# Initial credits on the cross-engine semaphores of the three adjacency passes, with every wait threshold shifted to match

A Trainium2 kernel in raw Bass, reviewed for correctness before it was run.

## The reference

~~~python
import numpy as np
import jax
import jax.numpy as jnp
def _softmax(x, axis=-1):
    return jax.nn.softmax(x, axis=axis)
def _gelu(x):
    return jax.nn.gelu(x, approximate=True)
def _silu(x):
    return jax.nn.silu(x)
def _sigmoid(x):
    return jax.nn.sigmoid(x)
def _layernorm(x, axis=-1, eps=1e-5):
    m = jnp.mean(x, axis=axis, keepdims=True)
    v = jnp.var(x, axis=axis, keepdims=True)
    return (x - m) / jnp.sqrt(v + eps)
def _scatter_add(tgt, idx, src, axis=0):
    return tgt.at[idx].add(src)
def _segment_sum(src, seg, n):
    return jax.ops.segment_sum(src, seg, n)
kernel_name = 'mk_adj_preln_d2_adj_64_ec429f'
def setup_inputs(seed: int = 0):
    np.random.seed(seed)
    _w = jnp.asarray
    def _rec_inputs():
        import jax
        import jax.numpy as jnp
        _gk = jax.random.key(seed)
        x = -0.001547 + 1.001 * jax.random.normal(jax.random.fold_in(_gk, 1), (8192, 64), jnp.float32)
        _a = jax.random.bernoulli(jax.random.fold_in(_gk, 2), 0.000976562, (8192, 8192))
        _a = jnp.logical_or(_a, jnp.swapaxes(_a, -1, -2))
        _a = jnp.logical_or(_a, jnp.eye(8192, dtype=bool))
        adj = _a.astype(jnp.int32)
        return x, adj
    x, adj = _rec_inputs()
    def _L0_gnn_setup():
        import jax, jax.numpy as jnp
        import numpy as np
        N = 4096
        C = 64
        GDEP = 2
        HID = 32
        ALPHA = 0.2
        NEG_INF = jnp.float32(-9000000000000000.0)
        def _gat_layer(h, adj_mask, W_l, lw, lb, a):
            Wh = h @ W_l
            L1, L2 = (lw[:C], lw[C:])
            u = Wh @ L1 @ a
            v = Wh @ L2 @ a
            c = lb @ a
            e = jax.nn.leaky_relu(u + v.T + c, negative_slope=ALPHA)
            scores = jnp.where(adj_mask, e, NEG_INF)
            att = jax.nn.softmax(scores, axis=1)
            return jax.nn.elu(att @ Wh)
        key = jax.random.key(seed)
        ks = jax.random.split(key, 8)
        x = jax.random.normal(ks[0], (N, C), jnp.float32)
        adj = jax.random.randint(ks[1], (N, N), 0, 2, jnp.int32)
        W = jax.random.normal(ks[2], (GDEP, C, C), jnp.float32) / np.sqrt(C)
        lin_w = jax.random.normal(ks[3], (GDEP, 2 * C, HID), jnp.float32) / np.sqrt(2 * C)
        lin_b = jnp.zeros((GDEP, HID), jnp.float32)
        attn = jax.random.normal(ks[4], (GDEP, HID, 1), jnp.float32) / np.sqrt(HID)
        mlp_w = jax.random.normal(ks[5], ((GDEP + 1) * C, C), jnp.float32) / np.sqrt((GDEP + 1) * C)
        mlp_b = jnp.zeros((C,), jnp.float32)
        return dict(x=x, adj=adj, W=W, lin_w=lin_w, lin_b=lin_b, attn=attn, mlp_w=mlp_w, mlp_b=mlp_b)
    _L0_gnn_all = _L0_gnn_setup()
    _L0_gnn_in = {k: v for k, v in _L0_gnn_all.items() if k in ('W', 'lin_w', 'lin_b', 'attn', 'mlp_w', 'mlp_b', )}
    del _L0_gnn_all
    def _L1_gnn_setup():
        import jax, jax.numpy as jnp
        import numpy as np
        N = 20000
        F = 64
        O = 64
        key = jax.random.key(seed)
        k1, k2, k3 = jax.random.split(key, 3)
        x = jax.random.normal(k1, (N, F), dtype=jnp.float32)
        adj = jax.random.randint(k2, (N, N), 0, 2, dtype=jnp.int32)
        stdv = float(np.sqrt(6.0 / (2 * F + O)))
        weight = jax.random.uniform(k3, (2 * F, O), dtype=jnp.float32, minval=-stdv, maxval=stdv)
        bias = jnp.zeros((O,), dtype=jnp.float32)
        return {'x': x, 'adj': adj, 'weight': weight, 'bias': bias}
    _L1_gnn_all = _L1_gnn_setup()
    _L1_gnn_in = {k: v for k, v in _L1_gnn_all.items() if k in ('weight', 'bias', )}
    del _L1_gnn_all
    return {
        "x": x,
        "adj": adj,
        "L0_gnn_W": _L0_gnn_in["W"],
        "L0_gnn_lin_w": _L0_gnn_in["lin_w"],
        "L0_gnn_lin_b": _L0_gnn_in["lin_b"],
        "L0_gnn_attn": _L0_gnn_in["attn"],
        "L0_gnn_mlp_w": _L0_gnn_in["mlp_w"],
        "L0_gnn_mlp_b": _L0_gnn_in["mlp_b"],
        "L1_gnn_weight": _L1_gnn_in["weight"],
        "L1_gnn_bias": _L1_gnn_in["bias"],
    }
def reference(x, adj, L0_gnn_W, L0_gnn_lin_w, L0_gnn_lin_b, L0_gnn_attn, L0_gnn_mlp_w, L0_gnn_mlp_b, L1_gnn_weight, L1_gnn_bias):
    import jax
    import jax.numpy as jnp
    def _L0_gnn_ref(x, adj, W, lin_w, lin_b, attn, mlp_w, mlp_b):
        import jax, jax.numpy as jnp
        import numpy as np
        N = 4096
        C = 64
        GDEP = 2
        HID = 32
        ALPHA = 0.2
        NEG_INF = jnp.float32(-9000000000000000.0)
        def _gat_layer(h, adj_mask, W_l, lw, lb, a):
            Wh = h @ W_l
            L1, L2 = (lw[:C], lw[C:])
            u = Wh @ L1 @ a
            v = Wh @ L2 @ a
            c = lb @ a
            e = jax.nn.leaky_relu(u + v.T + c, negative_slope=ALPHA)
            scores = jnp.where(adj_mask, e, NEG_INF)
            att = jax.nn.softmax(scores, axis=1)
            return jax.nn.elu(att @ Wh)
        mask = adj > 0
        h = x
        outs = [h]
        for i in range(GDEP):
            h = ALPHA * x + (1.0 - ALPHA) * _gat_layer(h, mask, W[i], lin_w[i], lin_b[i], attn[i])
            outs.append(h)
        ho = jnp.concatenate(outs, axis=-1)
        return ho @ mlp_w + mlp_b
    def _L1_gnn_ref(x, adj, weight, bias):
        import jax, jax.numpy as jnp
        import numpy as np
        N = 20000
        F = 64
        O = 64
        a = (adj == 1).astype(x.dtype)
        deg = jnp.sum(a, axis=1, keepdims=True)
        x1 = a @ x / deg
        n_x = jnp.concatenate([x1, x], axis=1)
        return n_x @ weight + bias
    h = jnp.maximum(_layernorm(x, axis=-1), 0.0)
    x = x + _L0_gnn_ref(h, adj, L0_gnn_W, L0_gnn_lin_w, L0_gnn_lin_b, L0_gnn_attn, L0_gnn_mlp_w, L0_gnn_mlp_b)
    h = jnp.maximum(_layernorm(x, axis=-1), 0.0)
    x = x + _L1_gnn_ref(h, adj, L1_gnn_weight, L1_gnn_bias)
    return x
_drawn_inputs = setup_inputs
def setup_inputs(seed=0):
    import zlib
    import numpy as np
    out = dict(_drawn_inputs(seed))
    spreads = {'L0_gnn_lin_b': (0.0, 0.8), 'L0_gnn_mlp_b': (0.0, 0.1), 'L1_gnn_bias': (0.0, 0.1)}
    factors = {'L0_gnn_lin_w': 3.44, 'L0_gnn_attn': 3.469}
    for name, (base, spread) in spreads.items():
        noise = np.random.default_rng([zlib.crc32(name.encode()), seed]).standard_normal(out[name].shape)
        drawn = base * np.exp(spread * noise) if base else spread * noise
        out[name] = jnp.asarray(drawn.astype(out[name].dtype))
    for name, factor in factors.items():
        out[name] = (out[name] * factor).astype(out[name].dtype)
    return out
~~~

## The kernel before

This version passed the check below.

Parts that the change does not touch are left out, as marked.

~~~python
import concourse.bass as bass
from concourse import mybir
from contextlib import ExitStack
FP32 = mybir.dt.float32
BF16 = mybir.dt.bfloat16
FP16 = mybir.dt.float16
FP8 = mybir.dt.float8e4
I32 = mybir.dt.int32
U32 = mybir.dt.uint32
U8 = mybir.dt.uint8
I8 = mybir.dt.int8
ALU = mybir.AluOpType
ACT = mybir.ActivationFunctionType
AX = mybir.AxisListType
RMAX = bass.bass_isa.ReduceOp.max
P = 128
N = 8192
C = 64
CE = C + 1
HID = 32
T = N // P
ALPHA = 0.2
EPS = 1e-5
SHIFT = 60.0
CHJ = 1024
NCH = N // CHJ
QC = CHJ // 256
TC = CHJ // P
RG1 = 512
IT1 = RG1 // P
NG1 = N // RG1
RG2 = 1024
IT2 = RG2 // P
NG2 = N // RG2
CB = CHJ * RG1 // P
WC = 3 * CE
ONE = 0x38383838
FSC = 4096.0
class Chain:
    def __init__(self, eng, sem, base=0):
        self.eng, self.sem, self.base, self.k = eng, sem, base, 0
    def step(self, ins):
        self.k += 1
        ins.then_inc(self.sem, 1)
        wait_apart(self.eng, self.sem, self.base + self.k)
def wait_apart(eng, sem, value):
    eng.wait_ge(sem, value)
    eng.nop(nofuse=True)
def gnn_program(nc, x, adj, w, lin_w, lin_b, attn, mlp_w, mlp_b, w1, bias1, out):
    ctx = ExitStack()
    with ctx:
        def sb(name, shape, dt):
            return ctx.enter_context(nc.sbuf_tensor(name, shape, dt))
        def sem(name):
            return ctx.enter_context(nc.semaphore(name))
        codes_d = nc.dram_tensor("codes_d", (NG1, NCH, P, CB), U8).ap()
        h0_d = nc.dram_tensor("h0_d", (P, T * C), FP32).ap()
        xres_d = nc.dram_tensor("xres_d", (P, T * C), FP32).ap()
        urow = sb("urow", [P, N], FP32)
        wsplit = sb("wsplit", [P, T, 2 * WC], BF16)
        hw = sb("hw", [P, T, CE], FP32)
        vu = sb("vu", [P, T, 2], FP32)
        negv = sb("negv", [P, T], FP32)
        rowf = sb("rowf", [P, T, 2], FP32)
        expv = sb("expv", [P, T, 2], FP32)
        meanw = sb("meanw", [P, CE], FP32)
        sm = sb("sm", [P, 8 * T], FP32)
        rsum = sb("rsum", [P, IT2, 2, CE], FP32)
        pa = sb("pa", [P, IT2, CE], FP32)
        pb = sb("pb", [P, IT2, CE], FP32)
        nonb = sb("nonb", [P, IT2], FP32)
        identf = sb("identf", [P, P], FP32)
        identb = sb("identb", [P, P], BF16)
        zeros = sb("zeros", [P, 512], BF16)
        onesf = sb("onesf", [P, P], FP32)
        waug = sb("waug", [C, 3, C + 2 + C], FP32)
        wub = sb("wub", [C, 2, P], FP32)
        wt = sb("wt", [C, 2, C], FP32)
        lwt = sb("lwt", [HID, 2, 2 * C], FP32)
        att = sb("att", [HID, 2], FP32)
        lb = sb("lb", [HID, 2], FP32)
        lbb = sb("lbb", [HID, 2, P], FP32)
        la = sb("la", [C, 2, 2], FP32)
# ... lines 84 to 90 left out
        KB = 1024
        bank = [ctx.enter_context(nc.psum_tensor(f"bank{i}", [P, 512], FP32)) for i in range(8)]
# ... lines 93 to 103 left out
        def pairs(ap):
            return ap.rearrange("p (q b) c -> p q (b c)", b=2)
        def layer_norm(dve, act, name, dst):
            s_c, s_cen, s_sq, s_rv, s_sd, s_h = (sem(f"{name}_{x}") for x in
                                                 ("chain", "centred", "squares", "recip", "root", "done"))
            mean, var = sm[:, 0:T], sm[:, T:2 * T]
# ... lines 110 to 112 left out
            def on_vector(dve):
# ... lines 114 to 123 left out
                nc.vector.tensor_scalar(dst, cen, 0.0, None, ALU.max).then_inc(s_h, 1)
            def on_scalar(act):
                act.wait_ge(s_cen, 1)
                nc.scalar.activation(sqr, cen, ACT.Square).then_inc(s_sq, 1)
                act.wait_ge(s_rv, 1)
                nc.scalar.activation(root, rec, ACT.Sqrt).then_inc(s_sd, 1)
            return on_vector, on_scalar, s_h
        x_in = sem("x_loaded")
        wts = sem("weights_loaded")
        const = sem("constants_made")
        la_p, la_s, wa_p, wa_s = sem("lin_attn_product"), sem("lin_attn_copied"), sem("w_attn_product"), sem("w_attn_copied")
        lbs, h0_st, prep = sem("bias_spread"), sem("h0_stored"), sem("x_bias_chain")
        ln0_v, ln0_s, ln0_done = layer_norm(None, None, "ln0", hw[:, :, 0:C])
        NW = 16
        with nc.Block() as block:
# ... lines 139 to 154 left out
            NWT = 16 * 11
            @block.gpsimd
            def _(pool):
                nc.gpsimd.memset(identf[:, :], 0.0).then_inc(const, 1)
                nc.gpsimd.memset(zeros[:, :], 0.0).then_inc(const, 1)
                nc.gpsimd.memset(onesf[:, :], 1.0).then_inc(const, 1)
                pool.wait_ge(const, 3)
                nc.gpsimd.affine_select(out=identf[:, :], in_=identf[:, :], compare_op=ALU.not_equal, fill=1.0,
                                        base=0, pattern=[[-1, P]], channel_multiplier=1).then_inc(const, 1)
                pool.wait_ge(const, 4)
                nc.gpsimd.tensor_copy(identb[:, :], identf[:, :]).then_inc(const, 1)
            @block.scalar
            def _(act):
                ln0_s(act)
            @block.vector
            def _(dve):
# ... lines 171 to 183 left out
            @block.tensor
            def _(pe):
                pe.wait_ge(wts, NWT)
                for l in range(2):
                    for k in range(2):
                        last = nc.tensor.matmul(bank[0][0:C, 2 * l + k:2 * l + k + 1],
                                                lwt[:, l, C * (1 - k):C * (2 - k)], att[:, l:l + 1], start=True, stop=True)
                last.then_inc(la_p, 1)
                pe.wait_ge(la_s, 1)
                for l in range(2):
                    nc.tensor.matmul(bank[1][0:C, 2 * l:2 * l + 2], wt[:, l, :], la[:, l, :], start=True, stop=True)
                pe.wait_ge(lbs, 1)
                for l in range(2):
                    last = nc.tensor.matmul(bank[2][:, l:l + 1], lbb[:, l, :], att[:, l:l + 1], start=True, stop=True)
                last.then_inc(wa_p, 1)
        def boundary(l):
            s = lambda n: sem(f"b{l}_{n}")
            loaded, negp, expd, h_ready = s("loaded"), s("neg_part"), s("exp_done"), s("h_ready")
            vch, htp, hte = s("vchain"), s("h_transposed"), s("h_copied")
# ... lines 203 to 207 left out
            NB = 16
            HB = 8
# ... lines 210 to 217 left out
            ht_all = at(0, 32 * KB, FP32)
            def split(ch, eng, s):
                base = s * 2 * KB
                for k in range(8):
                    ts = slice(8 * k, 8 * k + 8)
                    full = tmp[:, base:base + 8 * CE].rearrange("p (t c) -> p t c", c=CE)
                    rest = tmp[:, base + KB:base + KB + 8 * CE].rearrange("p (t c) -> p t c", c=CE)
                    part = [wsplit[:, ts, s * WC + j * CE:s * WC + (j + 1) * CE] for j in range(3)]
                    ch.step(eng.tensor_tensor(full, hw[:, ts, :],
                                              expv[:, ts, s:s + 1].to_broadcast([P, 8, CE]), ALU.mult))
                    ch.step(eng.tensor_copy(part[0], full))
                    ch.step(eng.tensor_tensor(rest, full, part[0], ALU.subtract))
                    ch.step(eng.tensor_copy(part[1], rest))
                    ch.step(eng.tensor_tensor(part[2], rest, part[1], ALU.subtract))
            with nc.Block() as block:
                @block.sync
# ... lines 234 to 241 left out
                @block.tensor
                def _(pe):
                    def transposes(k):
                        if k >= 2:
                            pe.wait_ge(hte, k - 1)
                        if l > 0:
                            pe.wait_ge(h_ready, k // 2 + 1)
                        for i in range(4):
                            last = nc.tensor.transpose(bank[k % 2][0:C, i * P:(i + 1) * P], hw[:, 4 * k + i, 0:C], identf[:, :])
                        last.then_inc(htp, 1)
                    transposes(0)
                    for k in range(NB):
                        if k + 1 < NB:
                            transposes(k + 1)
                        pe.wait_ge(hte, k + 1)
                        if k >= 2:
                            pe.wait_ge(out_v2, k - 1)
                            if gat:
                                pe.wait_ge(out_a, k - 1)
                        if gat:
                            nc.tensor.matmul(bank[2 + k % 2][:, :], wub[:, l, :], ht[:, 512 * k:512 * (k + 1)], start=True, stop=True)
# ... lines 263 to 271 left out
                    if gat:
                        pe.wait_ge(col, 1)
                        nc.tensor.matmul(bank[0][:, 0:CE], onesf[:, :], meanw[:, :], start=True, stop=True).then_inc(colp, 1)
                @block.scalar
                def _(act):
                    def exp_part(k):
                        if l > 0:
                            act.wait_ge(negp, k + 1)
                            nc.scalar.activation(expo(k), minp(k), ACT.Exp).then_inc(expd, 1)
                    exp_part(0)
                    for k in range(NB):
                        if k % 2 == 0 and k // 2 + 1 < HB:
                            exp_part(k // 2 + 1)
                        if gat:
                            act.wait_ge(prod, k + 1)
                            nc.scalar.activation(urow[:, 512 * k:512 * (k + 1)], bank[2 + k % 2][:, :], ACT.Identity,
                                                 bias=cb[:, l:l + 1])
# ... lines 289 to 291 left out
                    if gat:
                        act.wait_ge(ea, 1)
                        nc.scalar.activation(rowf[:, :, :], rowf[:, :, :], ACT.Exp)
                        nc.scalar.activation(expv[:, :, :], expv[:, :, :], ACT.Exp).then_inc(eb, 1)
                    else:
                        ln_s(act)
                @block.vector
                def _(dve):
# ... lines 300 to 353 left out
                        ch.step(nc.vector.tensor_scalar(meanw[:, :], bank[0][:, 0:CE], 1.0 / N, None, ALU.mult))
                        dve.wait_ge(eb, 1)
                        split(Chain(dve, wdone), nc.vector, 0)
                    else:
                        ln_v(dve)
                        dve.wait_ge(ln_done, 1)
                        big = ht_all[:, 0:T * C].rearrange("p (t c) -> p t c", c=C)
                        ch.step(nc.vector.tensor_scalar(big, nx[:, :, C:2 * C], FSC, None, ALU.mult))
                        ch.step(nc.vector.tensor_copy(wf16[:, :, 0:C], big))
                        ch.step(nc.vector.tensor_tensor(wf16[:, :, C:2 * C], big, wf16[:, :, 0:C], ALU.subtract))
                        ch.step(nc.vector.memset(wf16[:, :, 2 * C:2 * C + 1], 1.0))
                        ch.step(nc.vector.tensor_tensor(xr, xr, b1b[:, :].unsqueeze(1).to_broadcast([P, T, C]), ALU.add))
                @block.gpsimd
                def _(pool):
                    if gat:
                        pool.wait_ge(vm, 1)
                        nc.gpsimd.partition_all_reduce(vmall, vmax, P, RMAX).then_inc(vall, 1)
                        pool.wait_ge(eb, 1)
                        split(Chain(pool, pch), nc.gpsimd, 1)
        def rows_join(pool, nc, g, nt, ready, used, psem):
            STEPS = 5
            ch = Chain(pool, psem, g * STEPS)
            hwt = hw[:, bass.ds(g * nt, nt), :]
            f = rowf[:, bass.ds(g * nt, nt), :]
            a, b = pa[:, 0:nt, :], pb[:, 0:nt, :]
            ch.step(nc.gpsimd.tensor_tensor(a, rsum[:, 0:nt, 0, :], f[:, :, 0:1].to_broadcast([P, nt, CE]), ALU.mult))
            ch.step(nc.gpsimd.tensor_tensor(b, rsum[:, 0:nt, 1, :], f[:, :, 1:2].to_broadcast([P, nt, CE]), ALU.mult))
            ch.step(nc.gpsimd.tensor_tensor(a, a, b, ALU.add))
            ch.step(nc.gpsimd.tensor_scalar(nonb[:, 0:nt], a[:, :, C], 0.0, None, ALU.is_equal))
            ch.step(nc.gpsimd.tensor_tensor(b, meanw[:, :].unsqueeze(1).to_broadcast([P, nt, CE]),
                                            nonb[:, 0:nt].unsqueeze(2).to_broadcast([P, nt, CE]), ALU.mult))
            nc.gpsimd.tensor_tensor(hwt, a, b, ALU.add).then_inc(used, 1)
        def masks(dve, m8, s8, on, off, on_ready, off_ready, base):
            nc.vector.scalar_tensor_tensor(on, s8, ONE, m8, ALU.bitwise_and, ALU.bitwise_and).then_inc(on_ready, 1)
            wait_apart(dve, on_ready, base + 1)
            nc.vector.scalar_tensor_tensor(off, m8, ONE, on, ALU.bitwise_and, ALU.bitwise_xor).then_inc(off_ready, 1)
        def columns(buf, n_gh, it):
            v = buf.bitcast(FP8).rearrange("k (g q i b) -> k g q b i", g=n_gh, q=QC, b=2)
            gh, r = it // IT1, it % IT1
            q, b = r // 2, r % 2
            return [v[:, gh, t // 2, t % 2, 256 * q:256 * (q + 1)].rearrange("k (p b) -> k b p", b=2)[:, b, :]
                    for t in range(TC)]
        def first_layer():
            s = lambda n: sem(f"f_{n}")
            two = lambda n: [sem(f"f_{n}{i}") for i in range(2)]
            adj_in, coded, tp_done = two("adj_loaded"), two("coded"), two("codes_transposed")
            sgn, on_r, off_r, used = s("signs"), two("on_ready"), two("off_ready"), two("masks_used")
            out_of = [s(f"copied_bank{i}") for i in range(4)]
            m_st = [s(f"codes_stored{i}") for i in range(4)]
            acc_out, joined, pch = s("sums_taken"), s("rows_joined"), s("pool_chain")
            adjb = [at(i * 16 * KB, 16 * KB, I32).rearrange("p (t j) -> p t j", t=IT1) for i in range(2)]
            code = [at(32 * KB + i * 4 * KB, 4 * KB, FP8) for i in range(2)]
            mbuf = [at(40 * KB + i * 4 * KB, 4 * KB, U8) for i in range(4)]
            sbuf_ = [at(56 * KB + i * 4 * KB, 4 * KB, I8) for i in range(2)]
            onb = [at(64 * KB + i * 4 * KB, 4 * KB, U8) for i in range(2)]
            offb = [at(72 * KB + i * 4 * KB, 4 * KB, U8) for i in range(2)]
            adj_v = adj.rearrange("(g t p) j -> g p t j", t=IT1, p=P)
            H = NCH // 2
            acc = bank[0:4]
            with nc.Block() as block:
                @block.sync
                def _(sp):
                    with sp.Fori(0, NG1) as g:
                        for c in range(NCH):
                            wait_apart(sp, coded[c % 2], g * H + c // 2)
                            sp.dma_start(adjb[c % 2], adj_v[g, :, :, c * CHJ:(c + 1) * CHJ]).then_inc(adj_in[c % 2], 16)
                @block.scalar
                def _(act):
                    with act.Fori(0, NG1) as g:
                        for c in range(NCH):
                            wait_apart(act, on_r[c % 2], g * H + c // 2)
                            sv = sbuf_[c % 2].rearrange("k (q i b) -> k q b i", q=QC, b=2)
                            for t in range(TC):
                                last = nc.scalar.activation(sv[:, t // 2, t % 2, :], urow[:, bass.ds(g * RG1, RG1)], ACT.Sign,
                                                            bias=negv[:, c * TC + t:c * TC + t + 1], scale=-1.0)
                            last.then_inc(sgn, 1)
                            for h in range(2):
                                wait_apart(act, out_of[2 * (c % 2) + h], g * H + c // 2 + 1)
                            act.dma_start(codes_d[g, c], mbuf[c % 4]).then_inc(m_st[c % 4], 16)
                    for i in range(4):
                        act.wait_ge(m_st[i], 16 * NG1 * NCH // 4)
                @block.vector
                def _(dve):
                    def convert(g, c):
                        wait_apart(dve, adj_in[c % 2], (g * H + c // 2 + 1) * 16)
                        wait_apart(dve, tp_done[c % 2], (g * H + c // 2) * 2)
                        nc.vector.tensor_scalar(code[c % 2], adjb[c % 2].rearrange("p t j -> p (t j)"), 0.0, 1.5,
                                                ALU.max, ALU.min, saturate=False).then_inc(coded[c % 2], 1)
                    def group(g, last):
                        for c in range(NCH):
                            wait_apart(dve, m_st[c % 4], (g * 2 + c // 4) * 16)
                            for h in range(2):
                                b = 2 * (c % 2) + h
                                wait_apart(dve, tp_done[c % 2], (g * H + c // 2) * 2 + h + 1)
                                nc.vector.tensor_copy(mbuf[c % 4].bitcast(U32)[:, 512 * h:512 * (h + 1)],
                                                      bank[4 + b][:, :].bitcast(U32)).then_inc(out_of[b], 1)
                            for h in range(2):
                                wait_apart(dve, out_of[2 * (c % 2) + h], g * H + c // 2 + 1)
                            wait_apart(dve, sgn, g * NCH + c + 1)
                            wait_apart(dve, used[c % 2], (g * H + c // 2) * IT1)
                            masks(dve, mbuf[c % 4].bitcast(U32), sbuf_[c % 2].bitcast(U32), onb[c % 2].bitcast(U32),
                                  offb[c % 2].bitcast(U32), on_r[c % 2], off_r[c % 2], g * H + c // 2)
                            if not (last and c + 2 >= NCH):
                                convert(g, c + 2)
                        wait_apart(dve, joined, g)
                        for it in range(IT1):
                            wait_apart(dve, used[1], (g * H + H - 1) * IT1 + it + 1)
                            nc.vector.tensor_reduce(rsum[:, it, :, :], acc[it][:, 0:2 * WC].rearrange(
                                "p (s j c) -> p s c j", s=2, j=3), AX.X, ALU.add).then_inc(acc_out, 1)
                    convert(0, 0)
                    convert(0, 1)
                    with dve.Fori(0, NG1 - 1) as g:
                        group(g, False)
                    group(NG1 - 1, True)
                @block.gpsimd
                def _(pool):
                    with pool.Fori(0, NG1) as g:
                        wait_apart(pool, acc_out, (g + 1) * IT1)
                        rows_join(pool, nc, g, IT1, acc_out, joined, pch)
                @block.tensor
                def _(pe):
                    def transposes(g, c):
                        wait_apart(pe, coded[c % 2], g * H + c // 2 + 1)
                        cv = code[c % 2].bitcast(BF16).rearrange("p (t q k) -> p t q k", t=IT1, q=QC)
                        for h in range(2):
                            b = 2 * (c % 2) + h
                            wait_apart(pe, out_of[b], g * H + c // 2)
                            tp = bank[4 + b][:, :].bitcast(BF16)
                            for q in range(2):
                                for t in range(IT1):
                                    last = nc.tensor.transpose(tp[:, q * 512 + t * P:q * 512 + (t + 1) * P],
                                                               cv[:, t, 2 * h + q, :], identb[:, :])
                            last.then_inc(tp_done[c % 2], 1)
                    def group(g, last):
                        for c in range(NCH):
                            if not (last and c + 1 >= NCH):
                                transposes(g, c + 1)
                            wait_apart(pe, off_r[c % 2], g * H + c // 2 + 1)
                            if c == 0:
                                wait_apart(pe, acc_out, g * IT1)
                            for it in range(IT1):
                                if c == 0:
                                    nc.tensor.matmul(acc[it][:, 0:2 * WC], identb[:, :], zeros[:, 0:2 * WC], start=True, stop=False,
                                                     skip_group_check=True)
                                on_c, off_c = columns(onb[c % 2], 1, it), columns(offb[c % 2], 1, it)
                                for t in range(TC):
                                    nc.tensor.matmul(acc[it][:, 0:WC], on_c[t], wsplit[:, c * TC + t, 0:WC], start=False,
                                                     stop=False, skip_group_check=True)
                                    end = nc.tensor.matmul(acc[it][:, WC:2 * WC], off_c[t], wsplit[:, c * TC + t, WC:2 * WC], start=False,
                                                           stop=(c == NCH - 1 and t == TC - 1), skip_group_check=True)
                                end.then_inc(used[c % 2], 1)
                    transposes(0, 0)
                    with pe.Fori(0, NG1 - 1) as g:
                        group(g, False)
                    group(NG1 - 1, True)
        def later_layer():
            s = lambda n: sem(f"s_{n}")
            two = lambda n: [sem(f"s_{n}{i}") for i in range(2)]
            m_in, on_r, off_r, used = two("codes_loaded"), two("on_ready"), two("off_ready"), two("masks_used")
            sgn, joined, pch = s("signs"), s("rows_joined"), s("pool_chain")
            acc_out = [s(f"sums_taken{i}") for i in range(IT2)]
            mbuf, sbuf_, onb, offb = ([at((8 * i + 16 * k) * KB, 8 * KB, dt) for i in range(2)]
                                      for k, dt in enumerate((U8, I8, U8, U8)))
            H = NCH // 2
            GH = IT2 // IT1
            with nc.Block() as block:
                @block.sync
                def _(sp):
                    with sp.Fori(0, NG2) as g:
                        for c in range(NCH):
                            wait_apart(sp, off_r[c % 2], g * H + c // 2)
                            sp.dma_start(mbuf[c % 2].rearrange("p (a x) -> p a x", a=GH),
                                         codes_d[bass.ds(g * GH, GH), c].rearrange("a p x -> p a x")).then_inc(m_in[c % 2], 16)
                @block.scalar
                def _(act):
                    with act.Fori(0, NG2) as g:
                        for c in range(NCH):
                            wait_apart(act, on_r[c % 2], g * H + c // 2)
                            sv = sbuf_[c % 2].rearrange("k (a q i b) -> k q b a i", a=GH, q=QC, b=2)
                            for t in range(TC):
                                last = nc.scalar.activation(sv[:, t // 2, t % 2, :, :],
                                                            urow[:, bass.ds(g * RG2, RG2)].rearrange("p (a i) -> p a i", a=GH),
                                                            ACT.Sign, bias=negv[:, c * TC + t:c * TC + t + 1], scale=-1.0)
                            last.then_inc(sgn, 1)
                @block.vector
                def _(dve):
                    with dve.Fori(0, NG2) as g:
                        for c in range(NCH):
                            wait_apart(dve, m_in[c % 2], (g * H + c // 2 + 1) * 16)
                            wait_apart(dve, sgn, g * NCH + c + 1)
                            wait_apart(dve, used[c % 2], (g * H + c // 2) * IT2)
                            masks(dve, mbuf[c % 2].bitcast(U32), sbuf_[c % 2].bitcast(U32), onb[c % 2].bitcast(U32),
                                  offb[c % 2].bitcast(U32), on_r[c % 2], off_r[c % 2], g * H + c // 2)
                        wait_apart(dve, joined, g)
                        for it in range(IT2):
                            wait_apart(dve, used[1], (g * H + H - 1) * IT2 + it + 1)
                            nc.vector.tensor_reduce(rsum[:, it, :, :], bank[it][:, 0:2 * WC].rearrange(
                                "p (s j c) -> p s c j", s=2, j=3), AX.X, ALU.add).then_inc(acc_out[it], 1)
                @block.gpsimd
                def _(pool):
                    with pool.Fori(0, NG2) as g:
                        for it in range(IT2):
                            wait_apart(pool, acc_out[it], g + 1)
                        rows_join(pool, nc, g, IT2, None, joined, pch)
                @block.tensor
                def _(pe):
                    with pe.Fori(0, NG2) as g:
                        for c in range(NCH):
                            wait_apart(pe, off_r[c % 2], g * H + c // 2 + 1)
                            for it in range(IT2):
                                if c == 0:
                                    wait_apart(pe, acc_out[it], g)
                                    nc.tensor.matmul(bank[it][:, 0:2 * WC], identb[:, :], zeros[:, 0:2 * WC], start=True, stop=False,
                                                     skip_group_check=True)
                                on_c, off_c = columns(onb[c % 2], GH, it), columns(offb[c % 2], GH, it)
                                for t in range(TC):
                                    nc.tensor.matmul(bank[it][:, 0:WC], on_c[t], wsplit[:, c * TC + t, 0:WC], start=False,
                                                     stop=False, skip_group_check=True)
                                    end = nc.tensor.matmul(bank[it][:, WC:2 * WC], off_c[t], wsplit[:, c * TC + t, WC:2 * WC], start=False,
                                                           stop=(c == NCH - 1 and t == TC - 1), skip_group_check=True)
                                end.then_inc(used[c % 2], 1)
        def mean_layer():
            s = lambda n: sem(f"m_{n}")
            two = lambda n: [sem(f"m_{n}{i}") for i in range(2)]
            m_in, mixed, eq, used = two("codes_loaded"), two("mixed"), two("equal_one"), two("masks_used")
            taken = [s(f"sums_taken{i}") for i in range(3)]
            rd, vch = s("degree_inverted"), s("vchain")
            mbuf, ebuf = ([at((8 * i + 16 * k) * KB, 8 * KB, U8) for i in range(2)] for k in range(2))
            H = NCH // 2
            GH = IT2 // IT1
            MC = 2 * C + 1
            with nc.Block() as block:
                @block.sync
                def _(sp):
                    with sp.Fori(0, NG2) as g:
                        for c in range(NCH):
                            wait_apart(sp, mixed[c % 2], g * H + c // 2)
                            sp.dma_start(mbuf[c % 2].rearrange("p (a x) -> p a x", a=GH),
                                         codes_d[bass.ds(g * GH, GH), c].rearrange("a p x -> p a x")).then_inc(m_in[c % 2], 16)
                @block.vector
                def _(dve):
                    with dve.Fori(0, NG2) as g:
                        for c in range(NCH):
                            n = g * H + c // 2
                            wait_apart(dve, m_in[c % 2], (n + 1) * 16)
                            wait_apart(dve, used[c % 2], n * IT2)
                            m32, e32 = mbuf[c % 2].bitcast(U32), ebuf[c % 2].bitcast(U32)
                            nc.vector.scalar_tensor_tensor(e32, m32, 1, m32, ALU.logical_shift_left,
                                                           ALU.bitwise_xor).then_inc(mixed[c % 2], 1)
                            wait_apart(dve, mixed[c % 2], n + 1)
                            nc.vector.tensor_scalar(e32, e32, 0x08080808, None, ALU.bitwise_and).then_inc(eq[c % 2], 1)
                        for k in range(3):
                            nt = min(3, IT2 - 3 * k)
                            wait_apart(dve, used[1], (g * H + H - 1) * IT2 + 3 * k + nt)
                            av = bank[k][:, 0:nt * MC].rearrange("p (t c) -> p t c", c=MC)
                            dst = nx[:, bass.ds(g * IT2 + 3 * k, nt), 0:C]
                            ch = Chain(dve, vch, g * 3 + k)
                            nc.vector.reciprocal(nonb[:, 0:nt], av[:, :, 2 * C])
                            ch.step(nc.vector.tensor_reduce(pa[:, 0:nt, 0:C], av[:, :, 0:2 * C].rearrange(
                                "p t (j c) -> p t c j", j=2), AX.X, ALU.add))
                            nc.vector.scalar_tensor_tensor(dst, pa[:, 0:nt, 0:C], 1.0 / FSC,
                                                           nonb[:, 0:nt].unsqueeze(2).to_broadcast([P, nt, C]),
                                                           ALU.mult, ALU.mult).then_inc(taken[k], 1)
                            wait_apart(dve, taken[k], g + 1)
                @block.tensor
                def _(pe):
                    with pe.Fori(0, NG2) as g:
                        for c in range(NCH):
                            wait_apart(pe, eq[c % 2], g * H + c // 2 + 1)
                            for it in range(IT2):
                                k, o = it // 3, (it % 3) * MC
                                if c == 0 and it % 3 == 0:
                                    wait_apart(pe, taken[k], g)
                                    nc.tensor.matmul(bank[k][:, 0:3 * MC], identb[:, :], zeros[:, 0:3 * MC], start=True, stop=False,
                                                     skip_group_check=True)
                                cols = columns(ebuf[c % 2], GH, it)
                                for t in range(TC):
                                    end = nc.tensor.matmul(bank[k][:, o:o + MC], cols[t], wf16[:, c * TC + t, :], start=False,
                                                           stop=(c == NCH - 1 and t == TC - 1), skip_group_check=True)
                                end.then_inc(used[c % 2], 1)
        def finish():
            s = lambda n: sem(f"o_{n}")
            tp, cp, pr, ad, st = s("transposed"), s("copied"), s("products"), s("added"), s("stored")
            NB = 16
            nt = [at(i * 2 * KB, 2 * KB, FP32) for i in range(2)]
            with nc.Block() as block:
                @block.tensor
                def _(pe):
                    def transposes(k):
                        if k >= 2:
                            pe.wait_ge(cp, k - 1)
                        for i in range(4):
                            last = nc.tensor.transpose(bank[k % 2][:, i * P:(i + 1) * P], nx[:, 4 * k + i, :], identf[:, :])
                        last.then_inc(tp, 1)
                    transposes(0)
                    for k in range(NB):
                        if k + 1 < NB:
                            transposes(k + 1)
                        pe.wait_ge(cp, k + 1)
                        if k >= 2:
                            pe.wait_ge(ad, k - 1)
                        for i in range(4):
                            last = nc.tensor.matmul(bank[2 + k % 2][:, i * C:(i + 1) * C], nt[k % 2][:, i * P:(i + 1) * P], w1s[:, :],
                                                    start=True, stop=True)
                        last.then_inc(pr, 1)
                @block.scalar
                def _(act):
                    for k in range(NB):
                        act.wait_ge(tp, k + 1)
                        if k >= 2:
                            act.wait_ge(pr, k - 1)
                        nc.scalar.activation(nt[k % 2], bank[k % 2][:, :], ACT.Copy).then_inc(cp, 1)
                @block.vector
                def _(dve):
# ... lines 668 to 685 left out
_INS = ["x", "adj", "L0_gnn_W", "L0_gnn_lin_w", "L0_gnn_lin_b", "L0_gnn_attn", "L0_gnn_mlp_w", "L0_gnn_mlp_b",
        "L1_gnn_weight", "L1_gnn_bias"]
def kernel(**inputs):
# ... lines 689 to 694 left out
    for name in _INS:
        a = _np.ascontiguousarray(inputs[name])
        arrays[f"in_{name}"] = a
        args.append(nc.dram_tensor(f"in_{name}", a.shape, _mybir.dt.from_np(a.dtype), kind="ExternalInput").ap())
    o = nc.dram_tensor("out_0", (N, C), FP32, kind="ExternalOutput").ap()
# ... lines 700 to 703 left out
~~~

## The change

The looped passes (`first_layer`, `later_layer`, `mean_layer`) use semaphores as buffer-free credits, so the first trip of many waits asked for a count of zero. The change gives each of these semaphores one starting credit through `prime`, issued at the top of the block by the engine that later increments it. Matching waits go through `wait_primed`, which adds one to the threshold. The DMA store semaphores `m_st` get a starting credit of 16, so that every wait in the loops is for a positive count.

~~~diff
--- before.py
+++ after.py
@@ -45,8 +45,13 @@
         wait_apart(self.eng, self.sem, self.base + self.k)
 def wait_apart(eng, sem, value):
     eng.wait_ge(sem, value)
     eng.nop(nofuse=True)
+def prime(eng, *sems, by=1):
+    for sem in sems:
+        eng.sem_inc(sem, by)
+def wait_primed(eng, sem, value):
+    wait_apart(eng, sem, value + 1)
 def gnn_program(nc, x, adj, w, lin_w, lin_b, attn, mlp_w, mlp_b, w1, bias1, out):
     ctx = ExitStack()
     with ctx:
         def sb(name, shape, dt):
@@ -384,9 +389,9 @@
                                             nonb[:, 0:nt].unsqueeze(2).to_broadcast([P, nt, CE]), ALU.mult))
             nc.gpsimd.tensor_tensor(hwt, a, b, ALU.add).then_inc(used, 1)
         def masks(dve, m8, s8, on, off, on_ready, off_ready, base):
             nc.vector.scalar_tensor_tensor(on, s8, ONE, m8, ALU.bitwise_and, ALU.bitwise_and).then_inc(on_ready, 1)
-            wait_apart(dve, on_ready, base + 1)
+            wait_primed(dve, on_ready, base + 1)
             nc.vector.scalar_tensor_tensor(off, m8, ONE, on, ALU.bitwise_and, ALU.bitwise_xor).then_inc(off_ready, 1)
         def columns(buf, n_gh, it):
             v = buf.bitcast(FP8).rearrange("k (g q i b) -> k g q b i", g=n_gh, q=QC, b=2)
             gh, r = it // IT1, it % IT1
@@ -414,51 +419,53 @@
                 @block.sync
                 def _(sp):
                     with sp.Fori(0, NG1) as g:
                         for c in range(NCH):
-                            wait_apart(sp, coded[c % 2], g * H + c // 2)
+                            wait_primed(sp, coded[c % 2], g * H + c // 2)
                             sp.dma_start(adjb[c % 2], adj_v[g, :, :, c * CHJ:(c + 1) * CHJ]).then_inc(adj_in[c % 2], 16)
                 @block.scalar
                 def _(act):
+                    prime(act, *m_st, by=16)
                     with act.Fori(0, NG1) as g:
                         for c in range(NCH):
-                            wait_apart(act, on_r[c % 2], g * H + c // 2)
+                            wait_primed(act, on_r[c % 2], g * H + c // 2)
                             sv = sbuf_[c % 2].rearrange("k (q i b) -> k q b i", q=QC, b=2)
                             for t in range(TC):
                                 last = nc.scalar.activation(sv[:, t // 2, t % 2, :], urow[:, bass.ds(g * RG1, RG1)], ACT.Sign,
                                                             bias=negv[:, c * TC + t:c * TC + t + 1], scale=-1.0)
                             last.then_inc(sgn, 1)
                             for h in range(2):
-                                wait_apart(act, out_of[2 * (c % 2) + h], g * H + c // 2 + 1)
+                                wait_primed(act, out_of[2 * (c % 2) + h], g * H + c // 2 + 1)
                             act.dma_start(codes_d[g, c], mbuf[c % 4]).then_inc(m_st[c % 4], 16)
                     for i in range(4):
-                        act.wait_ge(m_st[i], 16 * NG1 * NCH // 4)
+                        act.wait_ge(m_st[i], 16 * (1 + NG1 * NCH // 4))
                 @block.vector
                 def _(dve):
+                    prime(dve, *coded, *on_r, *off_r, *out_of, acc_out)
                     def convert(g, c):
                         wait_apart(dve, adj_in[c % 2], (g * H + c // 2 + 1) * 16)
-                        wait_apart(dve, tp_done[c % 2], (g * H + c // 2) * 2)
+                        wait_primed(dve, tp_done[c % 2], (g * H + c // 2) * 2)
                         nc.vector.tensor_scalar(code[c % 2], adjb[c % 2].rearrange("p t j -> p (t j)"), 0.0, 1.5,
                                                 ALU.max, ALU.min, saturate=False).then_inc(coded[c % 2], 1)
                     def group(g, last):
                         for c in range(NCH):
-                            wait_apart(dve, m_st[c % 4], (g * 2 + c // 4) * 16)
+                            wait_apart(dve, m_st[c % 4], (g * 2 + c // 4 + 1) * 16)
                             for h in range(2):
                                 b = 2 * (c % 2) + h
-                                wait_apart(dve, tp_done[c % 2], (g * H + c // 2) * 2 + h + 1)
+                                wait_primed(dve, tp_done[c % 2], (g * H + c // 2) * 2 + h + 1)
                                 nc.vector.tensor_copy(mbuf[c % 4].bitcast(U32)[:, 512 * h:512 * (h + 1)],
                                                       bank[4 + b][:, :].bitcast(U32)).then_inc(out_of[b], 1)
                             for h in range(2):
-                                wait_apart(dve, out_of[2 * (c % 2) + h], g * H + c // 2 + 1)
+                                wait_primed(dve, out_of[2 * (c % 2) + h], g * H + c // 2 + 1)
                             wait_apart(dve, sgn, g * NCH + c + 1)
-                            wait_apart(dve, used[c % 2], (g * H + c // 2) * IT1)
+                            wait_primed(dve, used[c % 2], (g * H + c // 2) * IT1)
                             masks(dve, mbuf[c % 4].bitcast(U32), sbuf_[c % 2].bitcast(U32), onb[c % 2].bitcast(U32),
                                   offb[c % 2].bitcast(U32), on_r[c % 2], off_r[c % 2], g * H + c // 2)
                             if not (last and c + 2 >= NCH):
                                 convert(g, c + 2)
-                        wait_apart(dve, joined, g)
+                        wait_primed(dve, joined, g)
                         for it in range(IT1):
-                            wait_apart(dve, used[1], (g * H + H - 1) * IT1 + it + 1)
+                            wait_primed(dve, used[1], (g * H + H - 1) * IT1 + it + 1)
                             nc.vector.tensor_reduce(rsum[:, it, :, :], acc[it][:, 0:2 * WC].rearrange(
                                 "p (s j c) -> p s c j", s=2, j=3), AX.X, ALU.add).then_inc(acc_out, 1)
                     convert(0, 0)
                     convert(0, 1)
@@ -466,19 +473,21 @@
                         group(g, False)
                     group(NG1 - 1, True)
                 @block.gpsimd
                 def _(pool):
+                    prime(pool, joined)
                     with pool.Fori(0, NG1) as g:
-                        wait_apart(pool, acc_out, (g + 1) * IT1)
+                        wait_primed(pool, acc_out, (g + 1) * IT1)
                         rows_join(pool, nc, g, IT1, acc_out, joined, pch)
                 @block.tensor
                 def _(pe):
+                    prime(pe, *tp_done, *used)
                     def transposes(g, c):
-                        wait_apart(pe, coded[c % 2], g * H + c // 2 + 1)
+                        wait_primed(pe, coded[c % 2], g * H + c // 2 + 1)
                         cv = code[c % 2].bitcast(BF16).rearrange("p (t q k) -> p t q k", t=IT1, q=QC)
                         for h in range(2):
                             b = 2 * (c % 2) + h
-                            wait_apart(pe, out_of[b], g * H + c // 2)
+                            wait_primed(pe, out_of[b], g * H + c // 2)
                             tp = bank[4 + b][:, :].bitcast(BF16)
                             for q in range(2):
                                 for t in range(IT1):
                                     last = nc.tensor.transpose(tp[:, q * 512 + t * P:q * 512 + (t + 1) * P],
@@ -487,11 +496,11 @@
                     def group(g, last):
                         for c in range(NCH):
                             if not (last and c + 1 >= NCH):
                                 transposes(g, c + 1)
-                            wait_apart(pe, off_r[c % 2], g * H + c // 2 + 1)
+                            wait_primed(pe, off_r[c % 2], g * H + c // 2 + 1)
                             if c == 0:
-                                wait_apart(pe, acc_out, g * IT1)
+                                wait_primed(pe, acc_out, g * IT1)
                             for it in range(IT1):
                                 if c == 0:
                                     nc.tensor.matmul(acc[it][:, 0:2 * WC], identb[:, :], zeros[:, 0:2 * WC], start=True, stop=False,
                                                      skip_group_check=True)
@@ -520,50 +529,53 @@
                 @block.sync
                 def _(sp):
                     with sp.Fori(0, NG2) as g:
                         for c in range(NCH):
-                            wait_apart(sp, off_r[c % 2], g * H + c // 2)
+                            wait_primed(sp, off_r[c % 2], g * H + c // 2)
                             sp.dma_start(mbuf[c % 2].rearrange("p (a x) -> p a x", a=GH),
                                          codes_d[bass.ds(g * GH, GH), c].rearrange("a p x -> p a x")).then_inc(m_in[c % 2], 16)
                 @block.scalar
                 def _(act):
                     with act.Fori(0, NG2) as g:
                         for c in range(NCH):
-                            wait_apart(act, on_r[c % 2], g * H + c // 2)
+                            wait_primed(act, on_r[c % 2], g * H + c // 2)
                             sv = sbuf_[c % 2].rearrange("k (a q i b) -> k q b a i", a=GH, q=QC, b=2)
                             for t in range(TC):
                                 last = nc.scalar.activation(sv[:, t // 2, t % 2, :, :],
                                                             urow[:, bass.ds(g * RG2, RG2)].rearrange("p (a i) -> p a i", a=GH),
                                                             ACT.Sign, bias=negv[:, c * TC + t:c * TC + t + 1], scale=-1.0)
                             last.then_inc(sgn, 1)
                 @block.vector
                 def _(dve):
+                    prime(dve, *on_r, *off_r, *acc_out)
                     with dve.Fori(0, NG2) as g:
                         for c in range(NCH):
                             wait_apart(dve, m_in[c % 2], (g * H + c // 2 + 1) * 16)
                             wait_apart(dve, sgn, g * NCH + c + 1)
-                            wait_apart(dve, used[c % 2], (g * H + c // 2) * IT2)
+                            wait_primed(dve, used[c % 2], (g * H + c // 2) * IT2)
                             masks(dve, mbuf[c % 2].bitcast(U32), sbuf_[c % 2].bitcast(U32), onb[c % 2].bitcast(U32),
                                   offb[c % 2].bitcast(U32), on_r[c % 2], off_r[c % 2], g * H + c // 2)
-                        wait_apart(dve, joined, g)
+                        wait_primed(dve, joined, g)
                         for it in range(IT2):
-                            wait_apart(dve, used[1], (g * H + H - 1) * IT2 + it + 1)
+                            wait_primed(dve, used[1], (g * H + H - 1) * IT2 + it + 1)
                             nc.vector.tensor_reduce(rsum[:, it, :, :], bank[it][:, 0:2 * WC].rearrange(
                                 "p (s j c) -> p s c j", s=2, j=3), AX.X, ALU.add).then_inc(acc_out[it], 1)
                 @block.gpsimd
                 def _(pool):
+                    prime(pool, joined)
                     with pool.Fori(0, NG2) as g:
                         for it in range(IT2):
-                            wait_apart(pool, acc_out[it], g + 1)
+                            wait_primed(pool, acc_out[it], g + 1)
                         rows_join(pool, nc, g, IT2, None, joined, pch)
                 @block.tensor
                 def _(pe):
+                    prime(pe, *used)
                     with pe.Fori(0, NG2) as g:
                         for c in range(NCH):
-                            wait_apart(pe, off_r[c % 2], g * H + c // 2 + 1)
+                            wait_primed(pe, off_r[c % 2], g * H + c // 2 + 1)
                             for it in range(IT2):
                                 if c == 0:
-                                    wait_apart(pe, acc_out[it], g)
+                                    wait_primed(pe, acc_out[it], g)
                                     nc.tensor.matmul(bank[it][:, 0:2 * WC], identb[:, :], zeros[:, 0:2 * WC], start=True, stop=False,
                                                      skip_group_check=True)
                                 on_c, off_c = columns(onb[c % 2], GH, it), columns(offb[c % 2], GH, it)
                                 for t in range(TC):
@@ -586,26 +598,27 @@
                 @block.sync
                 def _(sp):
                     with sp.Fori(0, NG2) as g:
                         for c in range(NCH):
-                            wait_apart(sp, mixed[c % 2], g * H + c // 2)
+                            wait_primed(sp, mixed[c % 2], g * H + c // 2)
                             sp.dma_start(mbuf[c % 2].rearrange("p (a x) -> p a x", a=GH),
                                          codes_d[bass.ds(g * GH, GH), c].rearrange("a p x -> p a x")).then_inc(m_in[c % 2], 16)
                 @block.vector
                 def _(dve):
+                    prime(dve, *mixed, *taken)
                     with dve.Fori(0, NG2) as g:
                         for c in range(NCH):
                             n = g * H + c // 2
                             wait_apart(dve, m_in[c % 2], (n + 1) * 16)
-                            wait_apart(dve, used[c % 2], n * IT2)
+                            wait_primed(dve, used[c % 2], n * IT2)
                             m32, e32 = mbuf[c % 2].bitcast(U32), ebuf[c % 2].bitcast(U32)
                             nc.vector.scalar_tensor_tensor(e32, m32, 1, m32, ALU.logical_shift_left,
                                                            ALU.bitwise_xor).then_inc(mixed[c % 2], 1)
-                            wait_apart(dve, mixed[c % 2], n + 1)
+                            wait_primed(dve, mixed[c % 2], n + 1)
                             nc.vector.tensor_scalar(e32, e32, 0x08080808, None, ALU.bitwise_and).then_inc(eq[c % 2], 1)
                         for k in range(3):
                             nt = min(3, IT2 - 3 * k)
-                            wait_apart(dve, used[1], (g * H + H - 1) * IT2 + 3 * k + nt)
+                            wait_primed(dve, used[1], (g * H + H - 1) * IT2 + 3 * k + nt)
                             av = bank[k][:, 0:nt * MC].rearrange("p (t c) -> p t c", c=MC)
                             dst = nx[:, bass.ds(g * IT2 + 3 * k, nt), 0:C]
                             ch = Chain(dve, vch, g * 3 + k)
                             nc.vector.reciprocal(nonb[:, 0:nt], av[:, :, 2 * C])
@@ -613,18 +626,19 @@
                                 "p t (j c) -> p t c j", j=2), AX.X, ALU.add))
                             nc.vector.scalar_tensor_tensor(dst, pa[:, 0:nt, 0:C], 1.0 / FSC,
                                                            nonb[:, 0:nt].unsqueeze(2).to_broadcast([P, nt, C]),
                                                            ALU.mult, ALU.mult).then_inc(taken[k], 1)
-                            wait_apart(dve, taken[k], g + 1)
+                            wait_primed(dve, taken[k], g + 1)
                 @block.tensor
                 def _(pe):
+                    prime(pe, *used)
                     with pe.Fori(0, NG2) as g:
                         for c in range(NCH):
                             wait_apart(pe, eq[c % 2], g * H + c // 2 + 1)
                             for it in range(IT2):
                                 k, o = it // 3, (it % 3) * MC
                                 if c == 0 and it % 3 == 0:
-                                    wait_apart(pe, taken[k], g)
+                                    wait_primed(pe, taken[k], g)
                                     nc.tensor.matmul(bank[k][:, 0:3 * MC], identb[:, :], zeros[:, 0:3 * MC], start=True, stop=False,
                                                      skip_group_check=True)
                                 cols = columns(ebuf[c % 2], GH, it)
                                 for t in range(TC):
~~~

## The check

The check is the build for the chip, then a run in the instruction-level simulator with its race detector on. The run must end, and the outputs must be finite and agree with the reference within bounds. The ways it can end:

A. it passes
B. a data race: two accesses to the same memory (SBUF, PSUM or DRAM) that nothing orders, a PSUM bank conflict among them
C. a semaphore race: a wait that different increments can meet, or an increment or clear that is not ordered with a wait and can change what the wait sees
D. deadlock or hang: instructions wait on each other for ever, whether the build finds the cycle, the simulator stops, or the run times out
E. NaN or inf turns up in an output or on the way
F. wrong values: finite, but they differ from the reference by more than the check allows
G. a read of memory that was never written or still holds another tile's data, or an access out of bounds
H. the build refuses the kernel: no space, an operand or instruction that the hardware rules do not allow, or a check of the builder such as low-precision accumulation
I. the chip stops the program with an error

## The review, before the run

The arithmetic, operands, addresses and buffers are unchanged, and the earlier version passed. What can break is the semaphore bookkeeping: a primed semaphore with an unshifted wait (too early, a data race), a shifted wait with no prime (a hang), a prime that arrives too late, or an ambiguous count.

**first_layer, each wait against its prime**
- `coded`: primed by DVE, incremented by `convert`. The SP and PE waits are both shifted.
- `tp_done`: primed by PE. The wait in `convert` and the `+ h + 1` wait in `group` are shifted.
- `out_of`: primed by DVE. The ACT, DVE and PE waits are shifted.
- `on_r`: primed by DVE. The ACT wait and the wait inside `masks` are shifted.
- `off_r`: primed by DVE. The PE wait is shifted.
- `used`: primed by PE. The mask-reuse wait and the `used[1]` wait before the reduce are shifted.
- `acc_out`: primed by DVE; in this layer it is one semaphore and is passed unstarred. The Pool and PE waits are shifted.
- `joined`: primed by Pool. DVE now waits for `g + 1`. `rows_join` increments it through its `used` parameter, and its `ready` parameter is never read, so no wait hides there.
- `adj_in`, `sgn` and `pch` are neither primed nor shifted. Their smallest thresholds were already positive.

**later_layer**
- `masks` is shared, and this layer also primes `on_r` and `off_r`.
- `acc_out` is a list here and is starred in `prime`.
- `joined` and `used` are primed by Pool and PE. The SP wait on `off_r` is shifted.
- `m_in` and `sgn` are left alone consistently.

**mean_layer**
- `mixed` and `taken` are primed by DVE, and `used` by PE.
- All six waits on them are shifted, including DVE's own waits on `mixed` and `taken`.
- `eq`, `m_in` and `vch` are untouched on both sides.

**Deadlock**
Every `prime` call stands before its engine's first wait in the block, so the credits depend on nothing. SP needs `coded[0] >= 1`, which DVE supplies before it waits on `adj_in`. `convert(0, 0)` needs `tp_done[0] >= 1`, which PE supplies before it waits on `coded`. No cycle appears.

**Ambiguous counts**
A wait for 1 must be met by the prime, not by a real increment. The first real `coded` needs the DMA that SP issues after its wait. The first `used` needs `off_r`, which DVE raises after its own wait. The first `acc_out` needs PE matmuls issued after PE's wait. The first `joined` needs that group's `acc_out`. The prime and the real increments share an issuing engine, with the prime first. Each later threshold is the old one plus one.

**The place that deserves least trust: `m_st`**
It mixes an engine increment, `prime(act, *m_st, by=16)`, with completions from `act.dma_start(...)`. The Trainium skill's page "DMA: Bandwidth & Descriptors" advises a dedicated semaphore that is zero at first DMA use. A strict checker could object.

By numbers it holds. At g=0, c=0 DVE waits for 16, which is the prime. The first store waits on `out_of`, which DVE raises after that wait, so no DMA increment can contribute. At g=0, c=4 the wait is 32, the prime plus the whole first store. Only one store per `m_st[i]` is in flight, because DVE takes that wait before refilling `mbuf[c % 4]`. At g=1, c=0 the wait is 48, for two finished stores. The last wait is 16 × (1 + 32) = 528, matching 32 stores per semaphore.

**Build**
`by` is keyword-only after `*sems`, and both call forms are valid. `value + 1` on a loop expression has the same form as the old `base + 1`. No semaphore is added. The remaining risk is whether the builder accepts `sem_inc` with 16.

**Data and numerics**
A prime stands for the same "free at entry" state that a zero wait did, so no ordering is lost. No operand changes.

Chances: A 78%, B 3%, C 7%, D 4%, E 1%, F 1%, G 1%, H 4%, I 1%.

Forecast: A

## The result

The version passed the check.

## Which parts matter

Each of these was run through the same check:

- the change without its part at lines 431 to 460 (from `wait_apart(act, out_of[2 * (c % 2) + h], g * H + c // 2 + 1)`) of the kernel before: deadlocked ("DeadlockException: Deadlock detected! / simulate(): machine quiescent with 5 timeline(s) still parked — deadlock: /   core 0 I-1104: parked on SemWait { wait: SyncWait { sync_type: semaphore, id: 137, ant_name: Some("f_adj_loaded0"), wait_mode: sem_ge_imm, wait_value: Some(16), wait_reg: None }, receive_overhead_ns: 11 }")
- the change without its part at lines 470 to 493 (from `with pool.Fori(0, NG1) as g:`) of the kernel before: produced NaN or inf ("NonfiniteError: region has 911 nan elements, 5.560302734375%")

## Why

The change holds because it keeps each semaphore's bookkeeping balanced. A semaphore that starts one credit higher has every wait on it raised by one. Each increment therefore releases the same wait as in the earlier version, which passed.

**`coded`, at the start of `first_layer`.** In code order, SP runs `wait_primed(sp, coded[c % 2], g * H + c // 2)` and only then issues the load of `adjb[0]`. DVE runs `prime(dve, *coded, *on_r, *off_r, *out_of, acc_out)`, then `convert(0, 0)`, which waits on `adj_in[0]` before the instruction that increments `coded[0]`. SP needs a count of 1 on its first trip, and the prime supplies it with no wait ahead of it.

The first run decides this. It left out lines 431 to 460, and with them DVE's `prime`, while SP's shifted wait stayed. SP then waits for a `coded[0]` that DVE raises only after the load SP has not issued. The printed waiter, `f_adj_loaded0` with `wait_value: Some(16)`, is the DVE wait in `convert(0, 0)`. The message shows one of the five parked timelines; SP's place among the others follows from the code.

**`coded` and `tp_done`, on the PE side.** In the full change, PE's first `wait_primed(pe, coded[c % 2], g * H + c // 2 + 1)` asks for 2: the prime plus a real conversion. DVE's first `wait_primed(dve, tp_done[c % 2], (g * H + c // 2) * 2)` asks for 1, which is PE's prime.

The second run left out lines 470 to 493. PE's wait then asked for 1, which DVE's prime alone meets. `tp_done` was unprimed, so `convert(0, 0)` could pass only after `transposes(0, 0)` had raised it. The order was therefore reversed by force: PE transposed at least the first half of `code[0]` (`h` = 0, whose increment already meets DVE's wait) before this pass had written it. PE's `off_r` wait was unshifted too: it asked for 1, which DVE's prime alone meets, so PE's matmuls could read `onb[0]` before `masks` had written it, and that is the likely source of the non-finite result.

The message's 911 elements at 5.560302734375% make a total of 16384, the size of one 128 by 128 operand. It names the tensor, `region`, but not the slice of it. Why only part of it was NaN is not settled.

**Counts over the trips.** `used[1]` gains `H * IT1` = 16 per group in `first_layer`. The wait before the reduce of the last tile asks for 16 × (g + 1) + 1, the prime included. Pool's `acc_out` wait in group 0 asks for 5: one prime and four reduces.

**`m_st`.** ACT primes each semaphore by 16. DVE waits for `(g * 2 + c // 4 + 1) * 16`. At g = 0 this is 16 for c = 0 to 3 and 32 for c = 4 to 7, so `mbuf[c % 4]` is refilled only after its store has finished. The last wait is 528, one prime and 32 stores.

A prime without the shifted DVE wait would let c = 4 pass on the prime alone and rewrite `mbuf[0]` with its store perhaps still in flight. A shifted wait without the prime would stop DVE at c = 0, since the store needs `out_of`, which DVE raises later. The first shortened run contained the former, since ACT's prime stands outside the part left out, but DVE stopped in `convert(0, 0)` before it reached that wait. The latter was not run.

**What is not settled.** Both shortened runs left out parts of `first_layer` alone. The pairs in `later_layer` and `mean_layer` rest on reading the code and on the pass. No run isolates `m_st`, nor the prime and shift of any one semaphore. Nothing printed shows what the change gains.

## On a chip

The page "DMA: Bandwidth & Descriptors" in the Trainium skill says that a DMA semaphore should be a dedicated one and must be zero at its first DMA use. The kernel departs from that: each `m_st[i]` stands at 16 when its first store is issued. The thresholds remain multiples of 16 with one store in flight per semaphore, by the code, but nothing shown tests this starting value on a chip.

## The review in hindsight

The forecast was right. The deciding step was the walk through every semaphore against its prime, with the rule stated at the top: a prime without a shifted wait comes too early, a shifted wait without a prime can hang. The first shortened run shows the second half of that rule, and the second run, as far as the code explains it, fits the first half.

The deadlock paragraph also named the pair that mattered, SP's need for `coded[0] >= 1` before DVE waits on `adj_in`, which is the cycle the first run closed.

There is one real gap. The paragraph on ambiguous counts works out `coded`, `used`, `acc_out` and `joined`, and `m_st` later, but not `tp_done`, `out_of`, `on_r`, `off_r`, `mixed` or `taken`. Those first trips close the same way. PE's first `out_of` wait, for example, comes before the transposes whose `tp_done` DVE needs before it can raise `out_of`. The place named as least trusted, `m_st`, caused no failure in the check.

## What to carry to other kernels

When semaphores are given starting credits, list each one and check that the prime and every wait on it, on every engine and in shared helpers, move by the same amount. A wait shifted without its prime can deadlock. A prime without the shift lets a consumer run before its data exists, and this can surface as NaN rather than as a reported race. Put each prime before its engine's first wait in the block, so that the credit depends on no wait there. Do not take `m_st` as a model: the skill's rule is that a semaphore which DMAs increment is zero at its first DMA use.
